# A change to a kernel

A Trainium2 kernel in raw Bass. Each change is traced through the code before it is run; then its result is given, and at the end why.

## The inputs

From the reference program:

~~~python
kernel_name = 'mk_xattn_seq_d2_seqx_r2_98df86'
~~~

The reference program's inputs, by name, type and shape:

~~~text
x: float32 [16, 256, 512]
ctx_1024: float32 [16, 256, 512]
mask_BxSxS2_bk0: bool [16, 256, 256]
L0_xattn_qn_w: float32 [512]
L0_xattn_qn_b: float32 [512]
L0_xattn_cn_w: float32 [512]
L0_xattn_cn_b: float32 [512]
L0_xattn_n2_w: float32 [512]
L0_xattn_n2_b: float32 [512]
L0_xattn_q_w: float32 [512, 512]
L0_xattn_kv_w: float32 [512, 1024]
L0_xattn_proj_w: float32 [512, 512]
L0_xattn_proj_b: float32 [512]
L0_xattn_fc1_w: float32 [512, 2048]
L0_xattn_fc1_b: float32 [2048]
L0_xattn_fc2_w: float32 [2048, 512]
L0_xattn_fc2_b: float32 [512]
L1_xattn_Wq1: float32 [16, 512, 32]
L1_xattn_Wk1: float32 [16, 512, 32]
L1_xattn_Wv1: float32 [16, 512, 32]
L1_xattn_Wq2: float32 [16, 512, 32]
L1_xattn_Wk2: float32 [16, 512, 32]
L1_xattn_Wv2: float32 [16, 512, 32]
L1_xattn_ln1_g: float32 [512]
L1_xattn_ln1_b: float32 [512]
L1_xattn_ln2_g: float32 [512]
L1_xattn_ln2_b: float32 [512]
L1_xattn_ln3_g: float32 [512]
L1_xattn_ln3_b: float32 [512]
L1_xattn_fc1_w: float32 [512, 512]
L1_xattn_fc1_b: float32 [512]
L1_xattn_fc2_w: float32 [512, 512]
L1_xattn_fc2_b: float32 [512]
~~~

## The kernel

This version passes the check below. Parts that the changes do not touch are left out, as marked.

~~~python
import math
from contextlib import ExitStack
import numpy as np
import concourse.bass as bass
from concourse import mybir
F32 = mybir.dt.float32
F32R = mybir.dt.float32r
# ... lines 8 to 13 stand in the diff
P = 128
B, S, C = 16, 256, 512
H = 16
DH = C // H
KC = C // P
HC = P // DH
TT = S // P
HID = 4 * C
EPS = 1e-5
SCALE = float(DH) ** -0.5
# ... lines 24 to 29 stand in the diff
QUADS = P // QUAD
MLP_NT = 4
MLP_TURNS = B * S // (MLP_NT * P)
class Chain:
# ... lines 34 to 46 left out
    def hold(self, s):
        hold(self.eng, self.sem, self.base + self.k, s)
# ... lines 49 to 56 left out
def hold(eng, sem, value, s):
    eng.wait_ge(sem, value)
    eng.sem_inc(s["held"], 1)
# ... lines 60 to 67 left out
        self.nc.clear_and_free_semaphores(list(self.values()))
BASE = 16512
KB = 1024
# ... lines 71 to 77 stand in the diff
        assert self.end <= ROOM_END
    def __call__(self, name, shape, dt=F32):
        t = self.nc.alloc_sbuf_tensor_at(f"{self.kind}_{name}", shape, dt, offset=BASE + self.at)
        self.at += (math.prod(shape[1:]) * SIZE[dt] + 31) // 32 * 32
        assert self.at <= self.end, (self.kind, name)
        return t
class Common:
    def __init__(self, nc):
# ... lines 86 to 88 left out
        self.key = r("key", [P, S])
        self.iota = r("iota", [P, S], I32)
        self.own_head = r("own_head", [P, P])
# ... lines 92 to 97 stand in the diff
        return [ctx.enter_context(nc.psum_tensor(f"{kind}_{name}", [P, 512], F32)) for name in names]
OPENING, OPENED, ROOM = "opening", "opened", "room"
def side_by_side(phase, following):
    opened = following is None
    for word in phase:
        if word == ROOM and not opened:
            opened = next(following) == OPENED
# ... lines 105 to 110 stand in the diff
        for n, (a, c) in enumerate(PASSES):
            last = pe.matmul(out, lhs(k, a), rhs(k, c), start=(k == 0 and n == 0),
                             stop=(k == KC - 1 and n == len(PASSES) - 1))
    return last
def attention_phase(nc, kind, x_src, ctx_src, mask_src, dst, mats, vecs, common, last):
    masked_ctx, causal, cross = kind == "mask", kind == "causal", kind == "cross"
    lengths = not masked_ctx
    two = not causal
    NP = 4 if two else 2
# ... lines 120 to 131 left out
    def room(start, size):
        return Room(nc, kind, start, size)
# ... lines 134 to 138 left out
    if masked_ctx:
# ... lines 140 to 145 left out
        r = room(REST + 60 * KB, 12 * KB)
        quads = [r(f"{n}_by_quads", [P, TT * 4, P]) for n in ("x", "c")]
        t32.insert(0, r("x_turned", [P, 2, 2, S]))
        r = room(4 * SLOT, SLOT)
# ... lines 150 to 162 stand in the diff
        rs32 = r("rs32", [P, TT, 2 * HC, DH])
        wcol = r("wcol", [P, 4, KC])
        wraw = r("wraw", [P, 4, QUADS])
        sums = r("sums", [P, KC // 2, TT, 2 * HC])
        low = r("low", [P, 4, TT])
        rs = r("rs", [P, TT, 2 * HC])
        stats = r("stats", [P, 4, 6])
        mv = r("mv", [P, 4, 2])
# ... lines 171 to 177 stand in the diff
        prob = rest("prob", [P, 4, TT, S])
        x_in = rest("x_in", [P, TT, C])
        z = rest("z", [P, TT, C])
        res = rest("res", [P, TT, C])
        r = room(3 * SLOT, SLOT)
        QK = r("qk_parts", [P, 2, 4, S], F32R)
        V = r("v", [P, TT, H, DH])
        OT = [r("ot0", [P, S])]
        sums = r("sums", [P, KC // 2, TT, 2 * HC])
        low = r("low", [P, 4, TT])
# ... lines 188 to 207 left out
    if causal:
# ... lines 209 to 213 left out
        raw = [room(REST + at * KB, 8 * KB)(f"raw{i}", [P, KC, C])[:] for i, at in enumerate((44, 52, 36))]
    if cross:
# ... lines 216 to 228 left out
        stage = r("stage", [P, KC, C])
        raw = [stage[:]] + [r(f"raw{i}", [P, KC, C])[:] for i in (1, 2)]
# ... lines 231 to 240 left out
    where = dict(zip(
        {"mask": ("SC0", "SC1", "SC2", "SC3", "PT", "O", "W0", "W1"),
         "causal": ("SC0", "SC1", "W1", "O", "SC2", "SC3", "W0", "PT"),
         "cross": ("SC0", "SC1", "W0", "O", "SC2", "SC3", "W1", "PT")}[kind],
        banks(nc, kind, {
            "mask": ("scores0", "scores1", "scores2", "scores3", "probsT", "attended", "work0", "work1"),
# ... lines 247 to 252 stand in the diff
    def t_bank(b, k):
        if cross and isinstance(b, int) and b == 0:
# ... lines 255 to 266 left out
    POST_BANK = (W1, O) if cross else (SC[2], O)
    def shared(b):
        return isinstance(b, int) and (masked_ctx and b == B - 1 or cross and b == 0)
    def probs_bank(b, u):
# ... lines 271 to 276 stand in the diff
        if masked_ctx:
            return [(wraw[:, i, :], v) for i, v in enumerate(vecs[0:4])]
# ... lines 279 to 284 left out
    WIDTH = (P, S) if causal else (S, S)
    FROM = (0, P) if causal else (0, S)
    def sync(sp):
# ... lines 288 to 304 left out
        def rows_by_quads(b):
            if not isinstance(b, int) or b > 2:
                hold(sp, s["t_ps"], NP * (b - 1) + 2, s)
            for t in range(TT):
                at = x_src[bass.ds(b, 1), t * P:(t + 1) * P]
# ... lines 310 to 313 left out
        def rows_to_see(b):
            hold(sp, s["x_seen"], b, s)
            if isinstance(b, int) and b <= 2:
                sp.wait_ge(s["t_ps"], NP * b)
# ... lines 318 to 343 left out
        def store(b):
            hold(sp, s["out_ready"], b + 1, s)
            sp.dma_start(tokens(dst, b), (res if masked_ctx else y)[:]).then_inc(stored, IT)
        def load_matrix(i):
            if i >= 3 and cross:
                sp.wait_ge(s["w_lo_done"], KC * (i - 2))
            sp.dma_start(raw[i], (spread_rows if spread(i) else rows)(mats[i])).then_inc(s[f"stage_loaded{i}"], IT)
# ... lines 351 to 367 left out
        if causal:
            sp.wait_ge(last["t_lo"], KC * MLP_TURNS)
# ... lines 370 to 372 left out
            sp.wait_ge(last["x_biased"], MLP_NT * MLP_TURNS)
            sp.wait_ge(last["xn_ready"], MLP_NT * MLP_TURNS)
            load_matrix(2)
            sp.wait_ge(last["f2_step"], (HID // P - 1) * (MLP_TURNS - 1) + 4)
            load_vecs()
            yield OPENED
            sp.wait_ge(common.s["mlp_stored"], IT * MLP_TURNS)
# ... lines 380 to 402 left out
        def turn(b, prev=True, nxt=True, after=True, late=True):
            ending = cross and not nxt
            if ending and b == B - 1:
                sp.wait_ge(s["t_ps"], NP * B)
# ... lines 407 to 439 left out
        yield from turn(0, prev=False, late=False)
        yield from turn(1, late=False)
# ... lines 442 to 448 left out
        yield from turn(B, nxt=False, after=False)
# ... lines 450 to 455 left out
    def gpsimd(pool):
        def constants():
# ... lines 458 to 462 left out
            pool.affine_select(out=by_head, in_=by_head, compare_op=ALU.is_ge, fill=0.0, base=0,
                               pattern=[[-DH, HC], [0, DH]], channel_multiplier=1).then_inc(s["head_chain"], 1)
            pool.wait_ge(s["head_chain"], 2)
            pool.affine_select(out=by_head, in_=by_head, compare_op=ALU.is_ge, fill=0.0, base=DH - 1,
                               pattern=[[DH, HC], [0, DH]], channel_multiplier=-1).then_inc(s["head_chain"], 1)
# ... lines 468 to 476 left out
        if causal:
            pool.wait_ge(last["f2_step"], (HID // P - 1) * (MLP_TURNS - 1) + 4)
# ... lines 479 to 493 left out
        def gain(b, k):
            hold(pool, s["t_ps"], NP * b + k + 1, s)
            at = 2 * (k // 2)
            for i in range(2):
                ch = 2 * (k % 2) + i
                ins = pool.tensor_scalar(t32[k // 2][:, k % 2, i, :], t32[k // 2][:, k % 2, i, :],
                                         wcol[:, at, ch:ch + 1], wcol[:, at + 1, ch:ch + 1], ALU.mult, ALU.add)
            ins.then_inc(s["t_act"], 1)
        def turned_hi(b, k):
            if k % 2 == 0 and not (isinstance(b, int) and b == 0):
                pool.wait_ge(*((s["qk_ps"], KC * b) if k else (s["x_left"], b)))
# ... lines 505 to 510 stand in the diff
                pool.tensor_tensor(res[:, t], res[:, t], p_bias[:], ALU.add).then_inc(s["res_biased"], 1)
            pool.wait_ge(s["res_biased"], TT * b)
        def matrix_hi(i):
            pool.wait_ge(s[f"stage_loaded{i}"], IT)
            for k in range(KC):
                pool.tensor_copy(W[i][:, 0, k], raw[i][:, k]).then_inc(s["w_hi_done"], 1)
# ... lines 517 to 545 left out
        def last_norm(b):
# ... lines 547 to 550 left out
            for t in range(TT):
                ins = pool.tensor_scalar(y[:, t], (y if cross else res)[:, t], minus_mean[i][:, t:t + 1],
                                         rstd[i][:, t:t + 1], ALU.add, ALU.mult)
                ins.then_inc(s["normed"], 1)
            pool.wait_ge(s["normed"], TT * b)
            if causal:
                pool.sem_inc(s["res_free"], 1)
        def last_gain(b):
            gain, shift = (g3, b3) if cross else (g_rep, b_rep)
            for t in range(TT):
                pool.tensor_tensor(y[:, t], y[:, t], gain[:], ALU.mult).then_inc(s["gained"], 1)
# ... lines 562 to 566 left out
        def turn(b, prev=True, cur=True, nxt=True):
            if masked_ctx:
                if nxt:
                    normalise(b + 1)
                elif cur:
# ... lines 572 to 592 stand in the diff
                    query0(b, 1)
                    query0(b, 2)
# ... lines 595 to 637 left out
        if masked_ctx:
# ... lines 639 to 646 left out
            for t in range(TT):
                pool.tensor_scalar(c_in[:, t], c_in[:, t], minus_mean[:, TT + t:TT + t + 1],
                                   rstd[:, TT + t:TT + t + 1], ALU.add, ALU.mult).then_inc(s["x_ready"], 2)
# ... lines 650 to 672 left out
        yield from turn(0, prev=False)
# ... lines 674 to 681 left out
        yield from turn(B, cur=False, nxt=False)
# ... lines 683 to 685 left out
    def scalar(act):
# ... lines 687 to 691 left out
        def turned(b, k):
            act.wait_ge(s["t_ps"], NP * b + k + 1)
            if masked_ctx:
                at = 2 * (k // 2)
                for i in range(2):
                    ch = 2 * (k % 2) + i
                    ins = act.activation(t32[k // 2][:, k % 2, i, :], turned_rows(b, k)[:, i], ACT.Identity,
                                         scale=wcol[:, at, ch:ch + 1], bias=wcol[:, at + 1, ch:ch + 1])
                ins.then_inc(s["t_act"], 1)
                return
            if causal and k == 1 and (not isinstance(b, int) or b > 0):
                act.wait_ge(s["v_ps"], 2 * b)
            to = (xT if k < 2 else cT)[0][:, 2 * (k % 2):2 * (k % 2) + 2, :]
            act.activation(to, turned_rows(b, k), ACT.Copy).then_inc(s["t_hi"], 1)
        def qk(b, c):
# ... lines 707 to 715 left out
        def values(b, t):
            act.wait_ge(s["v_ps"], 2 * b + t + 1)
            if t == 0 and (not isinstance(b, int) or b > 0):
                act.wait_ge(s["av_done"], KC * b)
# ... lines 720 to 740 stand in the diff
        def attended(b, c, n=1):
            act.wait_ge(s["av_done"], KC * b + c + n)
            act.wait_ge(s["nan_done"], KC * b + c + n)
            for i in range(n):
                at = S * ((c + i) % 2)
                act.activation(OT[(c + i) % 2][:], O[:, at:at + S], ACT.Identity,
                               bias=nan0[:, (c + i) % KC:(c + i) % KC + 1]).then_inc(s["ot_done"], 1)
        def post_hi(b, p):
            if cross:
                act.wait_ge(s["post_ps"], 2 * (b - 1) + p + 1)
                for i in range(2):
                    ch = 2 * p + i
                    ins = act.activation(x2T[0][:, ch, :], POST_BANK[p][:, i * S:(i + 1) * S], ACT.Identity,
                                         scale=gb_col[:, 0, ch:ch + 1])
# ... lines 755 to 765 left out
        def relu(b, p):
            act.wait_ge(s["f1_ps"], 2 * (b - 1) + p + 1)
            act.wait_ge(s["bias_done"], 1)
            for i in range(2):
                m = 2 * p + i
                ins = act.activation(h32[:, m, :], (W0 if p else W1)[:, i * S:(i + 1) * S], ACT.Relu,
                                     bias=f1c[:, m:m + 1])
            ins.then_inc(s["f1_act"], 1)
        def mask_turn(b, prev, cur, nxt):
# ... lines 775 to 778 left out
            if prev:
                pair_kept(b, -1)
            if cur and prev:
                exps(b, 2)
# ... lines 783 to 791 stand in the diff
                post_hi(b, 1)
# ... lines 793 to 836 stand in the diff
            post_hi(b + 1, 0)
            if not nxt:
# ... lines 839 to 1039 left out
        if masked_ctx:
            act.wait_ge(s["first_rstd"], 2)
            for t in range(TT):
                act.activation(x_in[:, t], x_in[:, t], ACT.Identity, scale=rstd[:, t:t + 1],
                               bias=first_bias[:, t:t + 1]).then_inc(s["first_ready"], 1)
# ... lines 1045 to 1103 left out
    def vector(dve):
# ... lines 1105 to 1113 left out
        def turn_over(b, k):
            if masked_ctx:
                if k % 2 == 0:
                    dve.wait_ge(s[f"quads_loaded{k // 2}"], LOADS * b)
                dve.wait_ge(s["t_lo"], NP * (b - 1) + k + 1)
# ... lines 1119 to 1122 left out
            if cross:
# ... lines 1124 to 1128 left out
                dve.wait_ge(s["t_lo"], NP * (b - 1) + k + 1)
# ... lines 1130 to 1141 left out
            if isinstance(b, int) and b == 0:
                dve.wait_ge(last["t_act"], KC * MLP_TURNS)
            elif not isinstance(b, int) or b > 1:
                dve.wait_ge(s["t_lo"], NP * (b - 1) + k + 1)
# ... lines 1146 to 1148 left out
        def front(b):
            dve.wait_ge(s["x_loaded"], IT * (b + 1))
            if masked_ctx and isinstance(b, int) and b == 0:
                for i, sem in enumerate((s["first_var"], s["var_ready"])):
# ... lines 1153 to 1164 left out
                    dve.tensor_scalar(rstd[:, both], mv[:, both, 1], EPS, None, ALU.add).then_inc(sem, 1)
            elif masked_ctx:
# ... lines 1167 to 1176 left out
                dve.tensor_scalar(rstd[:], mv[:, :, 1], EPS, None, ALU.add).then_inc(s["var_ready"], 1)
# ... lines 1178 to 1183 left out
        def turned(b, k):
            dst_t = (xT if k < 2 else cT)
            sl = slice(2 * (k % 2), 2 * (k % 2) + 2)
            if masked_ctx:
                dve.wait_ge(s["t_hi"], NP * b + k + 1)
                dve.tensor_tensor(dst_t[1][:, sl, :], t32[k // 2][:, k % 2], dst_t[0][:, sl, :].bitcast(F32),
                                  ALU.subtract).then_inc(s["t_lo"], 1)
                return
            dve.wait_ge(s["t_hi"], NP * b + k + 1)
            dve.tensor_tensor(dst_t[1][:, sl, :], turned_rows(b, k), dst_t[0][:, sl, :].bitcast(F32), ALU.subtract
                              ).then_inc(s["t_lo"], 1)
        def qk_lo(b, c):
# ... lines 1196 to 1198 left out
            dve.tensor_tensor(QK[:, r, 0:4:3, :], G[:].rearrange("p (a s) -> p a s", a=2),
                              QK[:, r, 1:3, :].bitcast(F32), ALU.subtract).then_inc(s["qk_lo"], 1)
# ... lines 1201 to 1212 left out
        def mask_floats(b):
            dve.wait_ge(s["m_loaded"], IT * (b + 1))
            if not isinstance(b, int) or b > 0:
                dve.wait_ge(s["masked"], UNITS * b)
            dve.tensor_scalar(mask[:], m_in[:], F32_MAX, None, ALU.mult).then_inc(s["m_ready"], 1)
# ... lines 1218 to 1223 stand in the diff
                dve.wait_ge(s["m_ready"], b + 1)
            if h == 0 and not cross:
                hold(dve, s["s_ready"], KC * b + c + 1, s)
# ... lines 1227 to 1230 left out
            else:
                for qt in range(TT):
                    at = slice(FROM[qt], FROM[qt] + WIDTH[qt])
# ... lines 1234 to 1236 left out
            ins.then_inc(s["masked"], 1)
        def over_sums(b, p):
            dve.wait_ge(s["exp_done"], UNITS * b + 2 * HC * (p + 1))
            chain.done(dve.reciprocal(rs[:], sums[:, p]))
            chain.wait()
            dve.tensor_copy(rs32[:], rs[:].unsqueeze(3).to_broadcast([P, TT, 2 * HC, DH])).then_inc(s["rs_done"], 1)
        def normed(b, p):
            dve.wait_ge(s["z_ps"], 2 * b + p + 1)
            at = 2 * (p % 2)
            dve.tensor_tensor(z32[:, at:at + 2, :], OT[:].rearrange("p (c s) -> p c s", c=2),
                              O[:].rearrange("p (c s) -> p c s", c=2), ALU.mult).then_inc(s["z_done"], 2)
        def attended(b, c, n=1):
            dve.wait_ge(s["z_ps"], KC * b + c + n)
            c = c % KC
            some, at = slice(HC * (c % 2), HC * (c % 2 + n)), S * (c % 2)
# ... lines 1252 to 1256 left out
            dve.tensor_tensor(z[:, :, c * P:(c + n) * P].rearrange("p t (h d) -> p t h d", h=HC * n),
                              O[:, at:at + n * S].rearrange("p (t h d) -> p t h d", t=TT, h=HC * n),
                              own.unsqueeze(3).to_broadcast([P, TT, HC * n, DH]), ALU.mult).then_inc(s["z_done"], n)
        def ln_var(b, i):
# ... lines 1261 to 1265 left out
            dve.tensor_scalar(rstd[i][:], mv[:, :, 1], EPS, None, ALU.add).then_inc(s["lnvar"], 1)
# ... lines 1267 to 1272 left out
        def values(b, t):
            dve.wait_ge(s["v_ps"], 2 * b + t + 1)
            dve.tensor_copy(V[:, t], V_BANK[:].rearrange("p (h d) -> p h d", d=DH)).then_inc(s["v_ready"], 1)
# ... lines 1276 to 1286 left out
        def shift_through():
            dve.wait_ge(s["bias_ps"], 1)
            dve.tensor_tensor(f1c[:], W1[:, 0:KC], f1b[:], ALU.add).then_inc(s["bias_done"], 1)
# ... lines 1290 to 1314 left out
        def project(b, t):
# ... lines 1316 to 1318 left out
            dve.tensor_tensor(res[:, t], project_bank(b, t)[:], res[:, t], ALU.add).then_inc(s["proj_read"], 1)
# ... lines 1320 to 1329 left out
        def fed(b, t):
# ... lines 1331 to 1334 left out
            dve.tensor_tensor(y[:, t], W0[:], f2b[:], ALU.add).then_inc(s["proj_read"], 1)
# ... lines 1336 to 1348 left out
        def mask_turn(b, prev, cur, nxt, after=True):
# ... lines 1350 to 1385 left out
            if not nxt:
                yield ROOM
# ... lines 1388 to 1394 stand in the diff
            elif nxt:
                turn_over(b + 1, 3)
# ... lines 1397 to 1401 left out
                project(b, 1)
            minima(b, 3)
# ... lines 1404 to 1409 stand in the diff
            over_sums(b, 1)
            if not prev:
# ... lines 1412 to 1634 left out
        def last_shift():
            for t in range(TT):
                at = (B - 1) * TT + t
# ... lines 1638 to 1650 left out
        def cross_end(b):
# ... lines 1652 to 1714 left out
            for t in range(TT):
                dve.wait_ge(s["tail_rstd"], t + 1)
                dve.scalar_tensor_tensor(out=c_in[:, t], in0=c_in[:, t], scalar=rstd[1][:, t:t + 1], in1=b3[:],
                                         op0=ALU.mult, op1=ALU.add).then_inc(s["tail_ready"], 1)
        def turn(b, prev=True, cur=True, nxt=True, after=True):
# ... lines 1720 to 1806 left out
        yield from turn(0, prev=False)
# ... lines 1808 to 1817 left out
        yield from turn(B, cur=False, nxt=False)
        if cross:
            dve.sem_inc(common.s["past_cross"], 1)
    def tensor(pe):
# ... lines 1822 to 1864 left out
        def scores(b, c):
            n = KC * b + c + 1
            r = c % 2
            pe.wait_ge(s["qk_lo"], n)
            if lengths:
# ... lines 1870 to 1876 stand in the diff
                    for h in range(HC):
                        own = slice(h * DH, (h + 1) * DH)
                        ins = pe.matmul(SC[h][:, at], QK[own, r, 1 - a, qt * P:(qt + 1) * P],
                                        QK[own, r, 2 + p, 0:WIDTH[qt]], start=(m == 0),
# ... lines 1881 to 1887 left out
        def turn_probs(b, u):
            n = UNITS * b + u + 1
            h = u % HC
            pe.wait_ge(s["exp_done"], n)
# ... lines 1892 to 1898 stand in the diff
                    if kt * P < WIDTH[qt]:
                        ins = pe.transpose(probs_bank(b, u)[:, at:at + P], prob[:, u % 4, qt, kt * P:(kt + 1) * P],
                                           ident[:])
                        at += P
            ins.then_inc(s["pt_ready"], 1)
        def probs_free(b, c):
            turned_free(b, c)
# ... lines 1906 to 1917 stand in the diff
                for kt in range(TT):
# ... lines 1919 to 1927 stand in the diff
                for qt in range(TT):
                    at = S * (c % 2) + (n * qt + i) * P
                    ins = pe.transpose(O[:, at:at + P], OT[(c + i) % 2][:, qt * P:(qt + 1) * P], ident[:])
            ins.then_inc(s["z_ps"], n)
        def turn_sums(b, p):
            pe.wait_ge(s["rs_done"], 2 * b + p + 1)
            pe.wait_ge(s["ot_done"], 2 * b + p + 1)
            for i in range(2):
                for qt in range(TT):
                    ins = pe.transpose(O[:, i * S + qt * P:i * S + (qt + 1) * P],
                                       rs32[:, qt, HC * i:HC * (i + 1)].rearrange("p h d -> p (h d)"), ident[:])
            ins.then_inc(s["z_ps"], 1)
# ... lines 1940 to 2008 left out
        def scores_taken(b, u):
            pe.wait_ge(s["exp_done"], UNITS * b + u + 1)
# ... lines 2011 to 2020 left out
        def mask_turn(b, prev, cur, nxt):
            if prev:
                scores(b, 0)
                attend(b, -2, 2)
# ... lines 2025 to 2038 stand in the diff
            keys(b, 2)
            turn_probs(b, 4)
            turn_probs(b, 5)
            if prev:
                pe.wait_ge(s["post_lo"], 2 * b)
                pe.wait_ge(s["v_ready"], 2 * b + 2)
# ... lines 2045 to 2051 left out
            else:
                values(b, 1, 1)
            turn_probs(b, 7)
# ... lines 2055 to 2068 stand in the diff
            if prev:
                pe.wait_ge(s["proj_read"], TT * (b - 1) + 2)
# ... lines 2071 to 2077 stand in the diff
            if not nxt:
                project(b, 1, 1)
            if nxt and prev:
                pe.wait_ge(s["qk_lo"], KC * (b + 1))
                pe.wait_ge(s["t_lo"], NP * (b + 1) + 2)
                queries(b + 1, 0)
                pe.wait_ge(s["t_lo"], NP * (b + 2))
                keys(b + 1, 0)
            elif nxt:
                pe.wait_ge(s["qk_lo"], KC * (b + 1))
                pe.wait_ge(s["t_lo"], NP * (b + 1) + 2)
# ... lines 2089 to 2091 left out
            if nxt and not prev:
                pe.wait_ge(s["t_lo"], NP * (b + 2))
                keys(b + 1, 0)
            if nxt:
                if prev:
                    pe.wait_ge(s["proj_read"], TT * b + 1)
                else:
                    pe.wait_ge(s["v_ready"], 2 * b + 2)
# ... lines 2100 to 2106 left out
        def causal_turn(b, prev, cur, nxt):
# ... lines 2108 to 2135 left out
            pe.wait_ge(s["v_ready"], 2 * b + 1)
# ... lines 2137 to 2160 left out
            if nxt:
                pe.wait_ge(s["t_lo"], NP * (b + 1) + 1)
# ... lines 2163 to 2165 left out
            if nxt:
                pe.wait_ge(s["t_lo"], NP * (b + 2))
# ... lines 2168 to 2351 left out
        def first_keys():
            first_product(QK_BANK[:, S:2 * S], 1, lambda k, a: W[1][:, a, k, 0:P], lambda k, p: cT[p][:, k, :],
                          NP - 2).then_inc(s["qk_ps"], 1)
# ... lines 2355 to 2383 left out
        if causal:
            yield OPENING
            pe.wait_ge(last["gelu"], HID // P * MLP_TURNS)
# ... lines 2387 to 2394 left out
        if cross:
            pe.wait_ge(last["v_ready"], 2 * B)
# ... lines 2397 to 2418 left out
            pe.wait_ge(last["copied"], UNITS * (B - 1) + 12)
# ... lines 2420 to 2425 left out
            pe.wait_ge(last["exp_done"], UNITS * B)
            pe.wait_ge(last["copied"], UNITS * B - 1)
# ... lines 2428 to 2434 left out
            pe.wait_ge(last["copied"], UNITS * B)
# ... lines 2436 to 2454 left out
def mlp_phase(nc, x_src, dst, normed, w1, w2, n_w, n_b, b1, b2, common, last):
    NT, TURNS = MLP_NT, MLP_TURNS
    N = NT * P
    MH = HID // P
    x_t = x_src.rearrange("b s c -> (b s) c").rearrange("(n t p) c -> n p t c", t=NT, p=P)
    d_t = dst.rearrange("b s c -> (b s) c").rearrange("(n t p) c -> n p t c", t=NT, p=P)
# ... lines 2461 to 2471 stand in the diff
    b2r = r("b2r", [P, C])
    ncol = r("ncol", [P, 2, KC])
    b1col = r("b1col", [P, MH])
    stats = r("stats", [P, NT, 6])
# ... lines 2476 to 2493 left out
    def sync(sp):
        def load_piece(i):
            if i >= 2:
                sp.wait_ge(s["w_lo"], i - 1)
            sp.dma_start(stage[:, i % 2], pieces[i]).then_inc(s[f"stage_loaded{i % 2}"], IT)
        def normed_rows(b):
            hold(sp, s["xn_ready"], NT * (b + 1), s)
            sp.dma_start(n_t[bass.ds(b, 1)].rearrange("o p t c -> p (o t) c"), xn[:]).then_inc(s["xn_kept"], IT)
# ... lines 2502 to 2526 left out
        def turn(b, last=False):
# ... lines 2528 to 2542 left out
    def gpsimd(pool):
# ... lines 2544 to 2546 left out
        def residual(b, first=False):
# ... lines 2548 to 2550 left out
            for t in range(NT):
                pool.tensor_tensor(y[:, t], x[:, t], b2r[:], ALU.add).then_inc(s["x_biased"], 1)
# ... lines 2553 to 2566 left out
    def scalar(act):
        def matrix_hi(i, quarters=range(4)):
            act.wait_ge(s[f"stage_loaded{i % 2}"], IT * (i // 2 + 1))
            for k in quarters:
                act.activation(part_of(0, i)[:, k, :], stage[:, i % 2, k, :], ACT.Copy).then_inc(s["w_hi"], 1)
        def turned(b, k):
# ... lines 2573 to 2575 left out
            act.activation(xT32[:, k % 2, :], TB[k % 2][:], ACT.Identity, scale=ncol[:, 0, k:k + 1],
                           bias=ncol[:, 1, k:k + 1]).then_inc(s["t_act"], 1)
        def gelu(b, m):
            act.wait_ge(s["f1_ps"], MH * b + m + 1)
            act.activation(h32[:, m % 2, :], F1[m % 2][:], ACT.Gelu, bias=b1col[:, m:m + 1]).then_inc(s["gelu"], 1)
# ... lines 2581 to 2630 left out
    def vector(dve):
        dve.sem_inc(s["acc_read"], 1)
        def norm(b):
# ... lines 2634 to 2642 left out
            dve.tensor_scalar(rstd[:], mv[:, :, 1], EPS, None, ALU.add).then_inc(s["var_ready"], 1)
        def apply(b):
            dve.wait_ge(s["rstd_ready"], b + 1)
            if not isinstance(b, int) or b > 1:
# ... lines 2647 to 2652 stand in the diff
        def matrix_lo(i, quarters=range(4)):
            dve.wait_ge(s["w_hi"], 4 * i + quarters[-1] + 1)
            for k in quarters:
                ins = dve.tensor_tensor(part_of(1, i)[:, k, :], stage[:, i % 2, k, :],
# ... lines 2657 to 2678 left out
        def finish(b):
            dve.wait_ge(s["x_biased"], NT * (b + 1))
            for t in range(NT):
                dve.wait_ge(s["acc_ready"], NT * b + t + 1)
                ins = dve.tensor_tensor(y[:, t], ACC[t][:], y[:, t], ALU.add)
                ins.then_inc(s["acc_read"], 1)
            dve.wait_ge(s["acc_read"], NT * (b + 1) + 1)
# ... lines 2686 to 2745 left out
    def tensor(pe):
        def turn_over(k):
            if k == 0:
                pe.wait_ge(s["xn_ready"], NT)
# ... lines 2750 to 2765 left out
        def down(b, m, first=False):
            pe.wait_ge(s["h_lo"], MH * b + m + 1)
            if first and m % 4 == 0:
                pe.wait_ge(s["w_lo"], m // 2 + 2)
# ... lines 2770 to 2776 stand in the diff
                    pe.wait_ge(s["acc_read"], NT * b + t + 1 if t == 0 else NT * b + 1)
                for n, (a, p) in enumerate(PASSES):
# ... lines 2779 to 2812 left out
        yield from turn(0, first=True)
# ... lines 2814 to 2818 left out
def two_layers(nc, a, out):
# ... lines 2820 to 2823 left out
    common = Common(nc)
# ... lines 2825 to 2828 left out
    normed = nc.dram_tensor("normed_rows", [B, S, C], F32).ap()
# ... lines 2830 to 2891 left out
~~~

## The check

Each version is built for the chip and then run in the instruction-level simulator with its race detector on. The run must end, and the outputs must be finite and agree with the reference within bounds. A version can fail by a data race, a semaphore race, a deadlock, NaN or inf, wrong values, a read of memory that it has not written, or a refusal by the build. The simulator fills memory that was never written with NaN and refuses most reads of bytes that still belong to an earlier tile.

## Change 1, to the kernel above

~~~diff
--- before.py
+++ after.py
@@ -8,6 +8,7 @@
 BF16 = mybir.dt.bfloat16
 I32 = mybir.dt.int32
 U8 = mybir.dt.uint8
+F16 = mybir.dt.float16
 ALU = mybir.AluOpType
 ACT = mybir.ActivationFunctionType
 AX_X = mybir.AxisListType.X
@@ -24,6 +25,8 @@
 F32_MAX = float(np.finfo(np.float32).max)
 CUT = 2.0 ** 127
 TRI = 1e38
+LIFT = 10.0
+PARTS16 = ((0, 0), (0, 1), (0, 2), (1, 0), (1, 1))
 UNITS = KC * TT * 2
 IT = 16
 QUAD = 32
@@ -71,7 +74,7 @@
 SLOT = 16 * KB
 REST = 8 * SLOT
 ROOM_END = 212832
-SIZE = {F32: 4, F32R: 4, I32: 4, U8: 1}
+SIZE = {F32: 4, F32R: 4, I32: 4, U8: 1, F16: 2, BF16: 2}
 class Room:
     def __init__(self, nc, kind, start, size):
         self.nc, self.kind, self.at, self.end = nc, kind, start, start + size
@@ -92,6 +95,7 @@
         self.ones = r("ones", [P, P], F32R)
         self.keep = r("rows_that_count", [P, B * TT])
         self.largest = r("rows_largest", [P, B * TT])
+        self.v_low = r("values_low", [P, TT, 2, P], BF16)
         self.s = Signals(nc, "all")
 def banks(nc, kind, names):
     with ExitStack() as ctx:
@@ -105,6 +109,8 @@
     while not opened:
         opened = next(following) == OPENED
 PASSES = ((0, 0), (0, 1), (1, 0))
+def turned_by_pe(kind):
+    return KC // 2 * HC if kind == "mask" else UNITS
 def product(pe, out, lhs, rhs, half=None):
     last = None
     for k in range(KC) if half is None else range(KC // 2 * half, KC // 2 * (half + 1)):
@@ -150,13 +156,21 @@
         prob = r("prob", [P, 4, TT, S])
         V = r("v", [P, TT, H, DH])
         z32 = r("z32", [P, KC, S])
-        probT = room(5 * SLOT, SLOT)("probT", [P, 8, 512])
+        r = room(5 * SLOT, SLOT)
+        probT = r("probT", [P, 4, 512])
+        PT16 = r("probT_parts", [P, 2, 2, 2, TT, TT, P], F16)
+        prob_even = room(REST + 36 * KB, 8 * KB)("prob_even", [P, 4, TT, S])
+        prob_end = room(REST + 60 * KB, 8 * KB)("prob_end", [P, 4, TT, S])
+        raw_of = [room(at, 8 * KB)(f"raw{i}", [P, KC, C])[:]
+                  for i, at in enumerate((5 * SLOT, 5 * SLOT + 8 * KB, 4 * SLOT, REST + 44 * KB))]
         r = room(6 * SLOT, SLOT)
         zT = [r(f"zT_{part}", [P, KC, S], F32R) for part in ("hi", "lo")]
         res = r("res", [P, TT, C])
         p_bias = r("p_bias", [P, C])
+        VP = [r(f"v_part{i}", [P, TT, 2, P], BF16) for i in range(2)] + [common.v_low]
+        V_EVEN = V[:].rearrange("p t (g i h) d -> p t g i (h d)", g=2, i=2)[:, :, :, 0]
         r = room(7 * SLOT, SLOT)
-        stage = r("stage", [P, KC, C])
+        P16 = r("prob_parts", [P, 2, 2, 2, TT * S], F16)
         mask = r("mask", [P, TT, S])
         m_in = r("m_in", [P, TT, S], U8)
         OT = r("ot", [P, 2 * S])
@@ -171,7 +185,8 @@
         minus_mean = r("minus_mean", [P, 4])
         rstd = r("rstd", [P, 4])
         first_bias = r("first_bias", [P, TT])
-        raw = [probT[:, 0:4, :], probT[:, 4:8, :], prob[:].rearrange("p u t s -> p u (t s)"), stage[:]]
+        lifted = r("lifted", [P, 4, TT])
+        raw = raw_of
     else:
         xT = [rest(f"xT_{part}", [P, KC, S], F32R) for part in ("hi", "lo")]
         probT = rest("probT", [P, 8, 512])
@@ -247,6 +262,7 @@
             "causal": ("scores0", "scores1", "work1", "attended", "scores2", "scores3", "work0", "probsT"),
             "cross": ("scores0", "scores1", "work0", "attended", "scores2", "scores3", "work1", "probsT")}[kind])))
     SC = [where[f"SC{i}"] for i in range(HC)]
+    RING = 4 if masked_ctx else 8
     PT, O, W0, W1 = where["PT"], where["O"], where["W0"], where["W1"]
     HALF = C // 2
     T_BANK = (W1, O) if causal else (SC[2], SC[3], SC[2], SC[3])
@@ -271,6 +287,14 @@
         h = u % HC
         return PT if h == 3 or h == 2 and shared(b) else SC[h]
     END_BANK = (W0, PT, SC[2], SC[3])
+    def crossed(c):
+        return masked_ctx and c % 2 == 0
+    def turned_before(b, c):
+        return turned_by_pe(kind) * b + HC * (c // 2 if masked_ctx else c)
+    def probs(b, c):
+        if crossed(c):
+            return prob_end if isinstance(b, int) and b == B - 1 else prob_even
+        return prob
     s = Signals(nc, kind)
     stored = common.s[f"{kind}_stored"]
     def where_vecs():
@@ -505,6 +529,16 @@
             hold(pool, s["t_act"], NP * b + k + 1, s)
             pool.tensor_copy((cT if k // 2 else xT)[0][:, 2 * (k % 2):2 * (k % 2) + 2, :], t32[k // 2][:, k % 2]
                              ).then_inc(s["t_hi"], 1)
+        def low_halves(b, c, i):
+            pool.wait_ge(s["p_high"], 4 * b + c + i + 1)
+            pool.tensor_tensor(P16[:, i, 1], probs(b, c)[:, 2 * i:2 * i + 2].rearrange("p u t s -> p u (t s)"),
+                               P16[:, i, 0], ALU.subtract).then_inc(s["p_low"], 1)
+        def values_left(b):
+            pool.wait_ge(s["v_high"], b + 1)
+            pool.tensor_tensor(V_EVEN, V_EVEN, VP[0][:], ALU.subtract).then_inc(s["v_left"], 1)
+        def values_low(b):
+            pool.wait_ge(s["v_middle"], b + 1)
+            pool.tensor_tensor(VP[2][:], V_EVEN, VP[1][:], ALU.subtract).then_inc(s["v_low"], 1)
         def add_bias(b):
             pool.wait_ge(s["res_loaded"], IT * b)
             for t in range(TT):
@@ -572,21 +606,28 @@
                     yield ROOM
                 if prev:
                     add_bias(b)
-                if nxt and not prev:
-                    for k in range(NP):
-                        gain(b + 1, k)
-                        turned_hi(b + 1, k)
-                elif nxt:
+                if not cur:
+                    yield ROOM
+                    return
+                low_halves(b, 0, 0)
+                low_halves(b, 0, 1)
+                values_left(b)
+                if nxt:
                     gain(b + 1, 0)
                     gain(b + 1, 1)
+                    if not prev:
+                        values_low(b)
                     gain(b + 1, 2)
+                if prev or not nxt:
+                    values_low(b)
+                if nxt:
                     turned_hi(b + 1, 0)
                     turned_hi(b + 1, 1)
                     gain(b + 1, 3)
                     turned_hi(b + 1, 2)
                     turned_hi(b + 1, 3)
-                if not cur:
-                    yield ROOM
+                low_halves(b, 2, 0)
+                low_halves(b, 2, 1)
                 return
             if causal:
                 if cur:
@@ -720,21 +761,42 @@
             act.activation(V[:, t], V_BANK[:].rearrange("p (h d) -> p h d", d=DH), ACT.Copy
                            ).then_inc(s["v_ready"], 1)
         def exps(b, u):
-            act.wait_ge(s["masked"], UNITS * b + u + 1)
             c, h = u // HC, u % HC
+            if crossed(c):
+                act.wait_ge(s["lifted"], UNITS // 2 * b + HC * (c // 2) + h + 1)
+            else:
+                act.wait_ge(s["masked"], UNITS * b + u + 1)
             for qt in range(TT):
                 w = WIDTH[qt]
-                ins = act.activation(prob[:, u % 4, qt, 0:w], SC[h][:, FROM[qt]:FROM[qt] + w], ACT.Exp,
-                                     bias=low[:, u % 4, qt:qt + 1], scale=-1.0,
+                ins = act.activation(probs(b, c)[:, u % 4, qt, 0:w], SC[h][:, FROM[qt]:FROM[qt] + w], ACT.Exp,
+                                     bias=(lifted if crossed(c) else low)[:, u % 4, qt:qt + 1], scale=-1.0,
                                      accum_out=sums[:, c // 2, qt, HC * (c % 2) + h:HC * (c % 2) + h + 1])
             ins.then_inc(s["exp_done"], 1)
         def copy(b, u):
             c = u // HC
-            act.wait_ge(s["pt_ready"], UNITS * b + u + 1)
+            act.wait_ge(s["pt_ready"], turned_before(b, c) + u % HC + 1)
             if u % HC == 0 and (c >= 2 or not isinstance(b, int) or b > 0):
                 act.wait_ge(s["av_done"], KC * b + c - 1)
             n = sum(WIDTH)
-            act.activation(probT[:, u % 8, 0:n], probs_bank(b, u)[:, 0:n], ACT.Copy).then_inc(s["copied"], 1)
+            act.activation(probT[:, u % RING, 0:n], probs_bank(b, u)[:, 0:n], ACT.Copy).then_inc(s["copied"], 1)
+        def high_halves(b, c, i):
+            if i == 0 and (c >= 2 or not isinstance(b, int) or b > 0):
+                act.wait_ge(s["probs_turned"], 2 * IT * (2 * b + c // 2))
+            act.wait_ge(s["exp_done"], UNITS * b + HC * c + 2 * i + 2)
+            act.activation(P16[:, i, 0], probs(b, c)[:, 2 * i:2 * i + 2].rearrange("p u t s -> p u (t s)"), ACT.Copy
+                           ).then_inc(s["p_high"], 1)
+        def cross_over(b, c, i):
+            if i == 0 and (c >= 2 or not isinstance(b, int) or b > 0):
+                act.wait_ge(s["av_done"], KC * b + c - 1)
+            hold(act, s["p_low"], 4 * b + c + i + 1, s)
+            act.dma_start_transpose(PT16[:, i].rearrange("p a u q k s -> p (a u q k) s"),
+                                    P16[:, i].rearrange("p a u n -> p (a u n)")).then_inc(s["probs_turned"], IT)
+        def values_high(b):
+            act.wait_ge(s["v_ready"], 2 * b + 2)
+            act.activation(VP[0][:], V_EVEN, ACT.Copy).then_inc(s["v_high"], 1)
+        def values_middle(b):
+            act.wait_ge(s["v_left"], b + 1)
+            act.activation(VP[1][:], V_EVEN, ACT.Copy).then_inc(s["v_middle"], 1)
         def pair_kept(b, p):
             act.wait_ge(s["av_done"], KC * b + 2 * p + 2)
             act.activation(OT[:], O[:], ACT.Copy).then_inc(s["ot_done"], 1)
@@ -783,9 +845,8 @@
                 exps(b, 3)
                 qk(b, 1)
             if cur:
-                copy(b, 0)
-                copy(b, 1)
-                copy(b, 2)
+                high_halves(b, 0, 0)
+                high_halves(b, 0, 1)
             if not cur:
                 yield ROOM
             if prev:
@@ -793,44 +854,53 @@
             if not cur:
                 yield ROOM
                 return
-            copy(b, 3)
             if prev:
                 values(b, 1)
+                values_high(b)
             if not nxt:
                 yield ROOM
-            for u in (4, 5, 6):
-                exps(b, u)
+            exps(b, 4)
+            exps(b, 5)
+            cross_over(b, 0, 0)
+            exps(b, 6)
             exps(b, 7)
             qk(b, 2)
+            cross_over(b, 0, 1)
             copy(b, 4)
             copy(b, 5)
             copy(b, 6)
+            if prev:
+                values_middle(b)
             if not nxt:
                 yield ROOM
                 yield ROOM
             copy(b, 7)
             if not prev:
                 values(b, 1)
+                values_high(b)
             if not nxt:
                 yield ROOM
             for u in (8, 9, 10):
                 exps(b, u)
-            pair_kept(b, 0)
             exps(b, 11)
             qk(b, 3)
-            copy(b, 8)
-            copy(b, 9)
-            copy(b, 10)
+            if not prev:
+                values_middle(b)
+            high_halves(b, 2, 0)
+            high_halves(b, 2, 1)
+            pair_kept(b, 0)
             if not nxt:
                 yield ROOM
-            copy(b, 11)
-            for u in (12, 13, 14):
-                exps(b, u)
+            exps(b, 12)
+            exps(b, 13)
+            cross_over(b, 2, 0)
+            exps(b, 14)
             exps(b, 15)
             if not prev:
                 matrix_hi(3)
             if nxt:
                 qk(b + 1, 0)
+            cross_over(b, 2, 1)
             copy(b, 12)
             copy(b, 13)
             copy(b, 14)
@@ -1218,6 +1288,13 @@
         def minima(b, c, heads=range(HC)):
             for h in heads:
                 masks_and_minima(b, HC * c + h)
+                if crossed(c) and h > 0:
+                    lift(b, c, h - 1)
+            if crossed(c):
+                lift(b, c, HC - 1)
+        def lift(b, c, h):
+            dve.wait_ge(s["masked"], UNITS * b + HC * c + h + 1)
+            dve.tensor_scalar(lifted[:, h, :], low[:, h, :], LIFT, None, ALU.add).then_inc(s["lifted"], 1)
         def masks_and_minima(b, u):
             c, h = u // HC, u % HC
             if masked_ctx and u == 0:
@@ -1388,7 +1465,6 @@
             qk_lo(b, 3)
             if not prev:
                 turn_over(b + 1, 2)
-            normed(b, 0)
             if nxt and prev:
                 for k in range(NP):
                     turned(b + 1, k)
@@ -1404,6 +1480,7 @@
             if not nxt:
                 yield ROOM
                 project(b, 1)
+            normed(b, 0)
             if nxt and not prev:
                 turned(b + 1, 2)
                 turned(b + 1, 3)
@@ -1870,7 +1947,9 @@
                 pe.wait_ge(s["cut_ready"], n)
             if c > 0 or not isinstance(b, int) or b > 0:
                 pe.wait_ge(s["exp_done"], UNITS * b + HC * c)
-                pe.wait_ge(s["copied"], UNITS * b + HC * c - 1)
+                last_is_apart = 0 if crossed(c - 1) else 1
+                if not (isinstance(b, int) and turned_before(b, c) == 0):
+                    pe.wait_ge(s["copied"], turned_before(b, c) - last_is_apart)
             for qt in range(TT):
                 at = slice(FROM[qt], FROM[qt] + WIDTH[qt])
                 for m, (a, p) in enumerate(PASSES):
@@ -1892,7 +1971,7 @@
             if h == (2 if u >= 0 and shared(b) else 3):
                 probs_free(b, u // HC)
             if h == 3 and (cross and u < 0 or shared(b)):
-                pe.wait_ge(s["copied"], n - 1)
+                pe.wait_ge(s["copied"], turned_before(b, u // HC) + h)
             at = 0
             for kt in range(TT):
                 for qt in range(TT):
@@ -1906,12 +1985,15 @@
             if lengths and not (isinstance(b, int) and KC * b + c + 1 >= KC * B):
                 pe.wait_ge(s["len_ready"], KC * b + c + 2)
         def turned_free(b, c):
-            if c > 0 or not isinstance(b, int) or b > 0:
-                pe.wait_ge(s["copied"], UNITS * b + HC * c)
+            if not (isinstance(b, int) and turned_before(b, c) == 0):
+                pe.wait_ge(s["copied"], turned_before(b, c))
         def attend(b, c, n=1):
             pe.wait_ge(s["z_done"], KC * b + c + 1)
             for c in range(c, c + n):
-                pe.wait_ge(s["copied"], UNITS * b + HC * (c + 1))
+                if crossed(c):
+                    attend_parts(b, c)
+                    continue
+                pe.wait_ge(s["copied"], turned_before(b, c + 1))
                 if c == 0:
                     pe.wait_ge(s["v_ready"], 2 * b + 2)
                 at = S * (c % 2)
@@ -1919,9 +2001,22 @@
                     q0 = P if causal and kt else 0
                     for h in range(HC):
                         ins = pe.matmul(O[h * DH:(h + 1) * DH, at + q0:at + S], V[:, kt, HC * (c % KC) + h, :],
-                                        probT[:, (HC * c + h) % 8, kt * S:kt * S + S - q0],
+                                        probT[:, (HC * c + h) % RING, kt * S:kt * S + S - q0],
                                         start=(kt == 0), stop=(kt == 1))
                 ins.then_inc(s["av_done"], 1)
+        def attend_parts(b, c):
+            pe.wait_ge(s["probs_turned"], 2 * IT * (2 * b + c // 2 + 1))
+            if c == 0:
+                pe.wait_ge(s["v_low"], b + 1)
+            at = S * (c % 2)
+            for kt in range(TT):
+                for n, (a, v) in enumerate(PARTS16):
+                    for h in range(HC):
+                        ins = pe.matmul(O[h * DH:(h + 1) * DH, at:at + S],
+                                        VP[v][:, kt, c % KC // 2, h * DH:(h + 1) * DH],
+                                        PT16[:, h // 2, a, h % 2, :, kt, :],
+                                        start=(kt == 0 and n == 0), stop=(kt == 1 and n == len(PARTS16) - 1))
+            ins.then_inc(s["av_done"], 1)
         def attended(b, c, n=1):
             pe.wait_ge(s["ot_done"], KC * b + c + n)
             for i in range(n):
@@ -2025,14 +2120,9 @@
                 pe.wait_ge(s["qk_lo"], KC * b + 1)
                 queries(b, 1)
                 keys(b, 1)
-            turn_probs(b, 0)
-            turn_probs(b, 1)
-            if prev:
                 turn_sums(b, -1)
-            turn_probs(b, 2)
             pe.wait_ge(s["v_ready"], 2 * b + 1)
             values(b, 1, None if prev else 0)
-            turn_probs(b, 3)
             scores(b, 1)
             pe.wait_ge(s["qk_lo"], KC * b + 2)
             queries(b, 2)
@@ -2055,14 +2145,10 @@
             if not nxt:
                 yield ROOM
             scores(b, 2)
-            attend(b, 0, 2)
             pe.wait_ge(s["qk_lo"], KC * b + 3)
             queries(b, 3).then_inc(s["x_left"], 1)
             keys(b, 3)
-            turn_probs(b, 8)
-            turn_probs(b, 9)
-            turn_sums(b, 0)
-            turn_probs(b, 10)
+            attend(b, 0, 2)
             if not nxt:
                 scores_taken(b, 11)
                 yield ROOM
@@ -2071,7 +2157,7 @@
                 project(b, 1, 0)
                 if nxt:
                     project(b, 1, 1)
-            turn_probs(b, 11)
+            turn_sums(b, 0)
             if not nxt:
                 yield ROOM
             scores(b, 3)
@@ -2461,11 +2547,11 @@
     n_t = normed.rearrange("b s c -> (b s) c").rearrange("(n t p) c -> n p t c", t=NT, p=P)
     n_q = normed.rearrange("b s c -> (b s) c").rearrange("(n r) c -> n r c", r=N)
     r = Room(nc, "mlp", REST, 75 * KB)
-    xn = r("xn", [P, NT, C])
+    x = r("x", [P, NT, C])
     xT = [r(f"xT_{part}", [P, KC, N], F32R) for part in ("hi", "lo")]
     hT = [r(f"hT_{part}", [P, 2, N], F32R) for part in ("hi", "lo")]
     xT32 = r("xT", [P, 2, N])
-    x = r("x", [P, NT, C])
+    xn = r("xn", [P, NT, C])
     stage = r("stage", [P, 2, 4, 512])
     y = common.mlp_rows = r("y", [P, NT, C])
     h32 = r("h32", [P, 2, N])
@@ -2647,6 +2733,8 @@
                 dve.wait_ge(s["xn_kept"], IT * (b - 1))
             elif b == 1:
                 dve.wait_ge(s["t_ps"], KC)
+            else:
+                dve.wait_ge(last["p_low"], 4 * (B - 1))
             for t in range(NT):
                 dve.tensor_scalar(xn[:, t], x[:, t], mv[:, t, 0:1], rstd[:, t:t + 1], ALU.subtract, ALU.mult
                                   ).then_inc(s["xn_ready"], 1)
@@ -2770,7 +2858,7 @@
             for t in range(NT):
                 if first and m == 0:
                     if t == 0:
-                        pe.wait_ge(last["copied"], HC * KC * B)
+                        pe.wait_ge(last["copied"], turned_by_pe("mask") * B)
                     elif t == 1:
                         pe.wait_ge(last["z_done"], KC * B + 1)
                 if m == 0:
~~~

### Trace

1. Hunks in diff order.
 - F16, LIFT, PARTS16, SIZE entries.
 - `common.v_low`, 1 KiB, and `turned_by_pe`.
 - Mask-phase layout: `probT` halves, `PT16`, `prob_even`, `prob_end`, `raw_of`, `VP`, `V_EVEN`, `P16` in place of `stage`, `lifted`.
 - `RING`, `crossed`, `turned_before`, `probs`.
 - Pool: `low_halves`, `values_left`, `values_low`, and a new turn order.
 - ACT: `exps`, `copy`, `high_halves`, `cross_over` (a DMA transpose), `values_high`, `values_middle`, and a new turn order.
 - DVE: `lift`, and `normed(b, 0)` moved later.
 - PE: rebased `copied` counts, `attend_parts`, fewer `turn_probs`, `attend(b, 0, 2)` after `keys(b, 3)`.
 - MLP: `x` and `xn` swapped, a `p_low` wait, a `copied` total.

2. Space. Slot 5: `probT` 4·512·4 = 8192 bytes, `PT16` 32·128·2 = 8192; total 16384, exact. Slot 6: `zT` 8192, `res` 4096, `p_bias` 2048, two `VP` of 1024; 16384, exact. Slot 7: `P16` is 8·512·2 = 8192, the size of the old `stage`. `lifted` adds 32 bytes. `Common` grows by 1024; its room bounds are left out.

3. New overlaps at the start. `raw[1]` lies under `PT16`, first written by `cross_over(0, 0, 0)`. That follows `exp_done`, which needs scores and so the finished key matrix. `raw[2]` lies under `prob`, now first written at `exps(b, 4)`, later than before. `raw[3]` has moved off `P16`. These close.

4. Operand legality. The transpose input is F16 `[128, 2048]`, the output 16 blocks of 128. Column (a,u,q,k,s) becomes block (a,u,q,k), partition s. `PT16[:, h // 2, a, h % 2, :, kt, :]` is then key tile kt by 256 queries, as `O[..., at:at + S]` expects. The Trainium skill asks for 2-byte data, an SBUF destination and an HWDGE engine; ACT meets that, and all printed transposes sit on the ACT stream, so the two-stream corruption needs an unseen user. BF16 stationary with F16 moving mixes two 2-byte types; the Trainium skill does not say whether that mix is allowed.

5. Are the values right? With the lift the largest probability is e^10 ≈ 22026, below the F16 maximum, and `accum_out` is lifted with it, so the ratio is unchanged. Where `low` is near F32_MAX the 10 is absorbed, again in both. `V_EVEN` takes head groups 0 and 2; `c % KC // 2` gives 0 and 1, and for c = -2 gives 1. The one dropped product is low probability times the third V part, which is tiny.

6. Can `lift` stall or be overwritten? For h = 0..3 it follows `masked` = 16b+4c+h+1 in its own queue. `lifted` reaches 8b+4(c//2)+h+1, exactly what `exps` awaits. Rewriting `lifted` at c+2 follows `s_ready`, which follows `exp_done` of c+1. A partial `heads` call with crossed c would call `lift(b, c, 3)` early; no such mask call is printed.

7. `turned_before`: 8b+4(c//2). At b = 0: c=1 gives 0, c=3 gives 4; at b = 7: 56 and 60; the end gives 8·16 = 128, the MLP's new total. `scores(b, 3)` awaits 8b+4 because c = 2 is crossed; `scores(b, 2)` awaits 8b+3, the last copy being in PT. `copy(b, 4)` awaits `av_done` 4b, so c = 3 of the former batch has left the four-slot ring; `copy(b, 12)` awaits 4b+2. For causal and cross the formula returns the old 16b+4c.

8. P16, PT16 and the probabilities. `high_halves(b, 2, 0)` awaits `probs_turned` = 32(2b+1), the full total of the DMAs so far, so sharing one semaphore hides no partial completion. `cross_over` awaits 4b-1 or 4b+1 of `av_done`, releasing `PT16`. `exps(b, 8)` rewrites `prob_even` after `cross_over(b, 0, 1)` has held `p_low` 4b+2; `exps(b+1, 0)` comes after 4b+4.

9. V parts. `values(b, 0)` awaits `av_done` 4b before V changes, and that count implies `v_low` b and the last reads of `VP`. `v_high`, `v_left`, `v_middle`, `v_low` pass ACT, Pool, ACT, Pool, each with count b+1.

10. Deadlock, middle batch. PE: scores 0, attend -2/-1, scores 1, `turn_probs` 4 to 7, scores 2, keys 3, attend 0/1. Attend 0 needs `values_low`, which needs `values_middle` after copy 6, and gains 0 to 2, which need DVE turn-overs (position partly left out). Pool's `turned_hi(b+1, 0)` needs `x_left`, and k = 2 needs `qk_ps` 4(b+1); both are issued before attend 0, so no circle. `turn_sums(b, 0)` needs `pair_kept`, after `exps` 11, whose scores precede it. `normed(b, 0)` moved behind `minima(b, 3)`, whose scores follow `turn_sums`; no PE work printed between needs it. First batch: `values_high` follows copy 7 and `values_middle` follows `qk(b, 3)`; Pool's two gains between need only `t_ps`.

11. MLP swap. Offsets from REST: `x` 0–8 KiB, `xT` 8–24, `hT` 24–32, `xT32` 32–36, `xn` 36–44, `stage` 44–60, `y` 60–68. `xn` covers `prob_even`; the last batch uses `prob_end`, so `p_low` ≥ 4(B-1) = 60 frees it. `prob_end` covers the quads, whose last reads precede scores of batch B-1. `y` over `prob_end` is written by Pool; whether `residual(0)` lies behind the last `low_halves` is left out.

12. Does the causal phase still suit the swap? `raw2` at 36 KiB awaited `x_biased` and `xn_ready`, but now lies over `xn`. The earlier `sp.wait_ge(last["t_lo"], KC * MLP_TURNS)` covers PE's reads in turn 0; later turns reload stored rows, so the store should have ended too. Causal `xT` at 0–8 KiB now lies over `x`, read by Pool's last residual. ACT's first write follows the causal row load; whether that load stands behind `x_biased` is in lines 370–372, left out. The wait for the first MLP `x` load, now at REST, is left out as well. Neither can be made a fault from print.

13. Weighing. Rebased counters, buffer releases and shapes all agree. The riskiest new access is `xn` over `prob_even`, closed by `dve.wait_ge(last["p_low"], 4 * (B - 1))` with `prob_end` for the last batch. The remaining danger is a race around the moved `x`, on unseen lines. The forecast is a pass, with a data race as the main alternative.

Verdict before the run: it passes the check (chance of passing: 64 in 100).

### Result

The version failed with a data race.

~~~text
RaceCondition: Single-core race (core 0)
WRITE(causal_xT_hi_133) without proper synchronization with prior op READ(mlp_x_106) which is Pool instruction #443, but this WRITE is only synchronized with Pool instructions through #442.
Prior Instruction I-5425 :  PL TensorTensor wait:S[mlp_y_seen]>=R[Pool_tmp_5419] out=[dt.float32@mlp_y_114_set:[[2048, 128], [1, 512]]] in=[dt.float32@mlp_x_106_set:[[2048, 128], [1, 512]], dt.float32@mlp_b2r_116_set:[[512, 128], [1, 512]]] op=AluOpType.add  update:S[mlp_x_biased]++1
Current Instruction I-1249 : ACT Activation wait:S[causal_t_ps]>=1 out=[dt.float32r@causal_xT_hi_133_set:[[1024, 128], [1, 512]]] in=[dt.float32@causal_work1_set:[[512, 128], [1, 512]], 0, 1, 0] func=ActivationFunctionType.Copy  update:S[causal_t_hi]++1
~~~

## Trying a fix

Step 12 left this open. `causal_xT_hi` now overlies `mlp_x`; ACT's write I-1249 has only `causal_t_ps` >= 1, which does not cover Pool #443, the `residual` read I-5425. ACT must await `mlp_x_biased` = MLP_NT * MLP_TURNS = 32 before its first write; DVE's low half follows through `t_hi`.

~~~diff
--- before.py
+++ after.py
@@ -741,4 +741,6 @@
                 ins.then_inc(s["t_act"], 1)
                 return
+            if causal and k == 0 and isinstance(b, int) and b == 0:
+                act.wait_ge(last["x_biased"], MLP_NT * MLP_TURNS)
             if causal and k == 1 and (not isinstance(b, int) or b > 0):
                 act.wait_ge(s["v_ps"], 2 * b)
~~~

The count 32 is the final total of `x_biased`, so every residual read of `x` precedes both halves of `xT`. PE opens the causal phase only after every gelu, and the residual needs no later ACT work, so no circle is likely. No space or other count changes. The remaining risk is a second race hidden by this one, for instance at `raw2` over `xn`, or wrong values in the new passes. Chance of passing: 80 in 100.

The patched version passed the check.

The run confirms that the `x_biased` wait on ACT removes the reported race and that no other fault showed in the simulator; the patched version was not run on a chip. The patch cures the fault: the count 32 is the total of the residual reads. It keeps the whole change and gives up only an overlap, since the first `turned` write can no longer precede the last residual. The forecast of no circle rested on left-out lines of `residual` and of the turns; the run, not the printed code, settled it.

## Why change 1 failed

In the passing kernel `x` lay under `raw2`, and `sp.wait_ge(last["x_biased"], MLP_NT * MLP_TURNS)` stood before that load. The swap left the wait guarding the old place. The deciding rule comes from the message, and the Trainium skill's architecture page agrees: engines run in parallel, and unsynchronised access to one memory is a real hazard. A chip could add already overwritten rows; not run.

The trace in hindsight. Step 12 named the exact pair, then let it go: "whether that load stands behind `x_biased` is in lines 370–372, left out." It assumed that the row load might carry the missing order.

Printed sizes pointed the other way. Causal `xT` takes 8 KiB, `probT` 16 and `prob` 8, so `x_in` falls at 32–36 KiB if the room starts at `REST`. Those are the bytes of `xT32`, whose release is likely the printed `t_lo` wait of 4·8 = 32. That wait stands ahead of the `x_biased` wait, which comes before `load_matrix(2)`. The rows could thus be loaded and transposed with no `x_biased` behind them, and the printed `turned` itself awaits only `t_ps` at k = 0.

Step 13 then ranked `xn` over `prob_even` as the riskiest access, although that one had a new wait and `x` had none printed. Its sentence that the buffer releases all agree is false: the release of `x` to the causal `xT` was missing, and step 12 had just left it open.

Step 11's doubt about `y` over `prob_end` concerns lines that the repair does not alter, and the patched version raised no race there.

To carry over. When two buffers swap places in a room that the next phase reuses, list for each new place the next phase's first writer and trace the waits that stand behind that write back to the last access of the moved buffer by each engine or DMA. A wait that guarded the old address does not move with the buffer.
